# A change to a kernel

A Trainium2 kernel in raw Bass. Each change is traced through the code before it is run; then its result is given, and at the end why.

## The inputs

From the reference program:

~~~python
kernel_name = 'mk_dlrm_tower_d1_rec_r8_18ee69'
~~~

The reference program's inputs, by name, type and shape:

~~~text
dense_ctx: float32 [1024, 16]
ids: int32 [1024, 39]
tbl_0: float32 [12500, 16]
tbl_1: float32 [1250, 16]
tbl_2: float32 [12500, 16]
tbl_3: float32 [12500, 16]
tbl_4: float32 [12500, 16]
tbl_5: float32 [125000, 16]
tbl_6: float32 [1250, 16]
tbl_7: float32 [1250, 16]
tbl_8: float32 [1000, 16]
tbl_9: float32 [1000, 16]
tbl_10: float32 [12500, 16]
tbl_11: float32 [1250, 16]
tbl_12: float32 [1250, 16]
tbl_13: float32 [12500, 16]
tbl_14: float32 [12500, 16]
tbl_15: float32 [12500, 16]
tbl_16: float32 [12500, 16]
tbl_17: float32 [125000, 16]
tbl_18: float32 [125000, 16]
tbl_19: float32 [1000, 16]
tbl_20: float32 [1000, 16]
tbl_21: float32 [1250, 16]
tbl_22: float32 [1000, 16]
tbl_23: float32 [1000, 16]
tbl_24: float32 [12500, 16]
tbl_25: float32 [12500, 16]
tbl_26: float32 [125000, 16]
tbl_27: float32 [1250, 16]
tbl_28: float32 [12500, 16]
tbl_29: float32 [1250, 16]
tbl_30: float32 [1250, 16]
tbl_31: float32 [1250, 16]
tbl_32: float32 [125000, 16]
tbl_33: float32 [125000, 16]
tbl_34: float32 [12500, 16]
tbl_35: float32 [12500, 16]
tbl_36: float32 [125000, 16]
tbl_37: float32 [125000, 16]
tbl_38: float32 [12500, 16]
W_top1: float32 [400, 512]
b_top1: float32 [512]
W_top2: float32 [512, 256]
b_top2: float32 [256]
W_top3: float32 [256, 1]
L0_rec_f0: float32 [1521, 128]
L0_rec_f1: float32 [4992, 128]
L0_rec_f2: float32 [4992, 128]
~~~

## The kernel

This version passes the check below. Parts that the changes do not touch are left out, as marked.

~~~python
import concourse.bass as bass
from concourse import mybir
from contextlib import ExitStack
F32 = mybir.dt.float32
F32R = mybir.dt.float32r
I32 = mybir.dt.int32
ALU = mybir.AluOpType
ACT = mybir.ActivationFunctionType
AX = mybir.AxisListType
BATCH = 1024
FIELDS = 39
DIM = 16
CROSS = 128
DENSE = 16
HID1 = 512
HID2 = 256
DENSE3 = 64 + DENSE
TILE_B = 128
TILES = BATCH // TILE_B
TILE_COLS = TILE_B * DIM
GROUP_COLS = 512
GROUPS = TILE_COLS // GROUP_COLS
ROWS = 128
SLOTS = TILE_COLS // ROWS
SLOTS_G = SLOTS // GROUPS
SLOT_B = ROWS // DIM
SHIFTS = (FIELDS + 1) // 2
WHOLE = 6
CHUNKS = WHOLE + 1
PLACES = WHOLE + 1
COPIES = 128 // FIELDS
BLOCKS = tuple((i * FIELDS, min((i + 1) * FIELDS, 128), -WHOLE * i % FIELDS) for i in range(COPIES + 1))
REST_SHIFTS = 2
REST_RANGES = ((13, 21), (32, 42))
REST_LANES = tuple((REST_SHIFTS * sum(d - c for c, d in REST_RANGES[:r]), a, b) for r, (a, b) in enumerate(REST_RANGES))
REST = REST_SHIFTS * sum(b - a for a, b in REST_RANGES)
REST_FIRST = SHIFTS - REST_SHIFTS
SHIFT_PARTS = ((0, 2), (2, 4), (4, WHOLE))
SHIFT_DMAS = len(BLOCKS) + len(SHIFT_PARTS)
REST_DMAS = 2 * len(REST_RANGES)
UNITS = -(-FIELDS // 4)
RING = 5
VECTOR_UNITS = (2, 5, 8)
SCALAR_UNITS = tuple(u for u in range(UNITS) if u not in VECTOR_UNITS)
BY_VECTOR = CHUNKS
SPLIT_EVERY = 2
SPLIT = -(-CHUNKS // SPLIT_EVERY)
ODD = WHOLE // 2
PAIR_RING = 4
LANES = 4
TAKES = -(-FIELDS // LANES)
GROUP_B = GROUP_COLS // DIM
LAST_LANES = (FIELDS - (TAKES - 1) * LANES) * GROUP_B
EXTRA_TAKES = 4
STORED_ROWS = FIELDS * COPIES + EXTRA_TAKES * LANES
STORES = COPIES + 2
AHEAD = 3
TAKES_IN_PHASE = ((0, 1), (2, 3, 4, 5), (6, 7), (8, 9))
PRODUCTS_IN_PHASE = ((0, 1), (2, 3), (4, 6), (5,))
PRODUCT_ORDER = tuple(o for phase in PRODUCTS_IN_PHASE for o in phase)
FIRST_LAYER_AT_FIRST = {1: {4: 0, 6: 1, 8: 2}, 2: {0: 3, 1: 4, 2: 5, 4: 6}}
FIRST_LAYER_AT = ({4: 0, 7: 1}, {1: 2, 4: 3, 7: 4}, {2: 5, 4: 6}, {})
HIGH_X1_AT = (2, 6)
HIGH_ODD_AT = {(3, 3): 1, (0, 1): 3, (1, 6): 5}
LOW_ODD_AT = {(3, 4): 1, (0, 4): 3, (1, 4): 5}
# ... lines 66 to 69 left out
GRAM_AT = {i: ((i + 2) % SLOTS, 3) for i in range(SLOTS)} | {1: (4, 4), 2: (4, 8)}
COPY_GRAM_AT = {i: ((i + 2) % SLOTS, 6) for i in range(SLOTS)} | {0: (4, 1), 1: (4, 6), 2: (4, 9)}
THIRD_LAYER_FROM = (1, 8)
COPY_S3_AT = (3, 4)
X2_RING = 4
SPREAD_RING = 4
PAIRS = (FIELDS + 1) // 2
EMPTY_PLACE = FIELDS
def unit_fields(u):
    return 4 * u, min(4 * u + 4, FIELDS)
def chunk_rows(k):
    return 128 if k < WHOLE else REST
def chunk_pairs():
    pairs = {}
    for k in range(WHOLE):
        for a, b, start in BLOCKS:
            for p in range(a, b):
                pairs[p, k] = ((start + p - a) % FIELDS, (p + k) % FIELDS)
    for lane, a, b in REST_LANES:
        for c in range(REST_SHIFTS):
            for f in range(a, b):
                pairs[lane + c * (b - a) + f - a, WHOLE] = (f % FIELDS, (f + REST_FIRST + c) % FIELDS)
    return pairs
def cin_tower(nc, ids, bases, tables, ident, block_mask, w0a, w0b, w1, w2, dense_t, wt1, wt1d, bt1, wt2, bt2, wt3, out):
    with ExitStack() as ctx:
        def sb(name, shape, dt=F32):
            return ctx.enter_context(nc.sbuf_tensor(name, shape, dt))
        def bank(name):
            return ctx.enter_context(nc.psum_tensor(name, [128, 512], F32))
        def sem(name):
            return ctx.enter_context(nc.semaphore(name))
# ... lines 101 to 122 left out
        S = sb("S", [128, 3, BATCH])
# ... lines 124 to 126 left out
        rows = nc.dram_tensor("rows", (GROUPS, STORED_ROWS, GROUP_COLS), F32).ap()
        with nc.sbuf_tensor("moved", [128, 2 * PLACES + 2, GROUP_COLS], F32) as moved:
            shifted = moved[:, 0:2 * PLACES, :].rearrange("p (a k) n -> p a k n", a=2)
            rest = moved[0:REST, 2 * PLACES:2 * PLACES + 2, :]
        WT1h = sb("WT1h", [128, 3, HID1], F32R)
        WT1l = sb("WT1l", [128, 3, HID1], F32R)
        WT2h = sb("WT2h", [128, 2, 2 * HID2], F32R)
        WT2l = sb("WT2l", [128, 2, 2 * HID2], F32R)
        dense3 = (x1h[0:DENSE3, 0, :], x1l[0:DENSE3, 0, :])
        WT1d3 = pairs_h[0:DENSE3, 3, :]
        WT1d3_raw = sb("WT1d3_raw", [DENSE3, HID1])
        dense3_raw = sb("dense3_raw", [DENSE3, 2, BATCH // 2])
        WT1_raw = sb("WT1_raw", [128, 3, HID1])
        WT2_raw = WT1_raw[:, 0:2, :]
        S0h, S0l = pairs_h[:, 0:3, :], pairs_l[:, 0:3, :]
        Sh = (S0h, W1h[:, 0:3 * 512].rearrange("p (c n) -> p c n", c=3))
        Sl = (S0l, W1l[:, 0:3 * 512].rearrange("p (c n) -> p c n", c=3))
        hid1 = scaled[:, 0, 0:8, :, :].rearrange("p (k c) m j -> p k (c m j)", k=HID1 // 128)
        hid2 = scaled[:, 0, 8:12, :, :].rearrange("p (k c) m j -> p k (c m j)", k=HID2 // 128)
        hid1h = W1h[:, 3 * 512:3 * 512 + 2048].rearrange("p (k n) -> p k n", k=HID1 // 128)
        hid1l = W1l[:, 3 * 512:3 * 512 + 2048].rearrange("p (k n) -> p k n", k=HID1 // 128)
        y = x2[:, 0, 0:TILES]
        every, low_context, low_weights = slice(0, 128), slice(32, 32 + DENSE), slice(64, 64 + DENSE)
        SPLITS = ([(S[:, c, 0:512], Sh[0][:, c, :], Sl[0][:, c, :], every) for c in range(3)]
                  + [(WT1_raw[:, c, :], WT1h[:, c, :], WT1l[:, c, :], every) for c in range(3)]
                  + [(WT1d3_raw[:], WT1d3, WT1d3[low_weights, :], low_weights)]
                  + [(dense3_raw[:, 0, :], dense3[0], dense3[0][low_context, :], low_context)]
                  + [(WT2_raw[:, c, :], WT2h[:, c, :], WT2l[:, c, :], every) for c in range(2)]
                  + [(dense3_raw[:, 1, :], dense3[1], dense3[1][low_context, :], low_context)])
        SPLIT_HIGH_AT = {11: (0, 1), 12: (2, 3), 13: (4, 5, 6), 14: (7, 8), 15: (9, 10)}
        SPLIT_LOW_AT = ((12, 3), (12, 4), (13, 3), (13, 4), (14, 2), (14, 3), (14, 4), (15, 2))
        w0_a = shifted[0:128, 0, 0:CHUNKS, 0:CROSS]
        w0_b = shifted[0:128, 1, 0:CHUNKS, 0:CROSS]
        ring = [bank(f"ring{i}") for i in range(RING)]
        x1_ps = bank("x1_ps")
        misc_ps = bank("misc_ps")
        gram_ps = bank("gram_ps")
        weights_in = sem("weights_in")
        tower_in = sem("tower_in")
        tower2_in = sem("tower2_in")
        w1_in = sem("w1_in")
        w1_high = sem("w1_high")
        w1_low = sem("w1_low")
        w0_summed = sem("w0_summed")
        ones_set = sem("ones_set")
        empty_set = sem("empty_set")
        idx_in = sem("idx_in")
        idx_made = sem("idx_made")
        stored = sem("stored")
        gathered = [sem("gathered0"), sem("gathered1")]
        first_base_in = sem("first_base_in")
        rest_in = sem("rest_in")
        stacked_in = sem("stacked_in")
        first_shifted_in = [sem(f"first_shifted_in{k}") for k in range(len(SHIFT_PARTS))]
        shifted_in = [sem("shifted_in0"), sem("shifted_in1")]
        x0r_turned = sem("x0r_turned")
        x0r_copied = sem("x0r_copied")
        x0r_in = [[sem(f"x0r_in{p}_{j}") for j in range(SLOTS_G)] for p in range(2)]
        first_products = sem("first_products")
        products_made = sem("products_made")
# ... lines 187 to 199 left out
        spread_made = sem("spread_made")
        gram_made = sem("gram_made")
# ... lines 202 to 207 left out
        hid1_low = sem("hid1_low")
        tower_high = sem("tower_high")
        tower_low = sem("tower_low")
        sums_high = sem("sums_high")
        sums_low = sem("sums_low")
# ... lines 213 to 217 left out
        NS = len(SCALAR_UNITS)
        NV = len(VECTOR_UNITS)
        def product_made(n, o):
            if isinstance(n, int) and n == 0:
                return first_products, o + 1
            before = o if isinstance(n, int) and n == 1 else PRODUCT_ORDER.index(o)
            return products_made, (n - 1) * CHUNKS + before + 1
        def pair_place(g, o):
            return PAIR_RING if o == WHOLE else (WHOLE * (g % 2) + o) % PAIR_RING
        def place_used(n, o):
            if o == WHOLE:
                return pairs_used, n * CHUNKS
            if o >= PAIR_RING:
                return pairs_used, n * CHUNKS + o - PAIR_RING + 1
            return pairs_used, (n - 1) * CHUNKS + o + WHOLE - PAIR_RING + 1
        def product_parts(g, o):
            if o == WHOLE:
                return rest[:, 0, :], rest[:, 1, :]
            return shifted[:, g % 2, 0, :], shifted[:, g % 2, o + 1, :]
        def group_in(t, g):
            return shifted_in[g % 2], (t * (GROUPS // 2) + g // 2 + g % 2) * SHIFT_DMAS * 16
        def x0r_ready(t, g, j):
            if isinstance(t, int) and t == 0 and g < 2:
                return x0r_copied, g + 1
            return x0r_in[g % 2][j], (t * (GROUPS // 2) + g // 2) * 16
        def rows_gathered(t, g):
            return gathered[g % 2], (t * (GROUPS // 2) + g // 2 + 1) * TAKES * 16
        def scaled_before(u, slot):
            if u in VECTOR_UNITS:
                return vector_scaled, slot * NV + VECTOR_UNITS.index(u) + 1
            return scalar_scaled, slot * NS + SCALAR_UNITS.index(u) + 1
        def tiles(body):
            for t in range(TILES):
                body(t, t == 0, int(t < TILES - 1))
        def base_dma(eng, g, i, signal):
            a, b, start = BLOCKS[i]
            eng.dma_start(shifted[a:b, g % 2, 0, :], rows[g, start:start + b - a, :]).then_inc(signal, 16)
        def chunks_dma(eng, g, a, b, signal):
            eng.dma_start(shifted[:, g % 2, 1 + a:1 + b, :],
                          bass.AP(tensor=rows.tensor, offset=rows[g, a:a + 1, :].offset,
                                  ap=[[GROUP_COLS, 128], [GROUP_COLS, b - a], [1, GROUP_COLS]])
                          ).then_inc(signal, 16)
        def rest_dma(eng, g):
            for lane, a, b in REST_LANES:
                lanes = slice(lane, lane + REST_SHIFTS * (b - a))
                for side, first, step in ((0, a, 0), (1, a + REST_FIRST, GROUP_COLS)):
                    eng.dma_start(rest[lanes, side, :],
                                  bass.AP(tensor=rows.tensor, offset=rows[g, first:first + 1, :].offset,
                                          ap=[[step, REST_SHIFTS], [GROUP_COLS, b - a], [1, GROUP_COLS]])
                                  ).then_inc(rest_in, 16)
        block = ctx.enter_context(nc.Block())
        @block.sync
        def _(sp):
# ... lines 271 to 277 left out
            def store_group(t, g):
                n = t * GROUPS + g
                sp.wait_ge(*rows_gathered(t, g))
                p = g % 2
                whole = (TAKES - 1) * LANES
                part = rows[g, 0:COPIES * FIELDS, :].rearrange("(c f) n -> c f n", c=COPIES)
                for c in range(COPIES):
                    sp.dma_start(part[c, 0:whole, :].rearrange("(i q) (b d) -> (q b) i d", q=LANES, d=DIM),
                                 emb[:, p, 0:TAKES - 1, :]).then_inc(stored, 16)
                sp.dma_start(part[:, whole:FIELDS, :].rearrange("c q (b d) -> (q b) c d", d=DIM),
                             emb[0:LAST_LANES, p, TAKES - 1:TAKES, :].to_broadcast([LAST_LANES, COPIES, DIM])
                             ).then_inc(stored, 16)
                sp.dma_start(rows[g, COPIES * FIELDS:STORED_ROWS, :]
                             .rearrange("(i q) (b d) -> (q b) i d", q=LANES, d=DIM),
                             emb[:, p, 0:EXTRA_TAKES, :]).then_inc(stored, 16)
            def shift_group(t, g):
                n = t * GROUPS + g
                if isinstance(n, int) and n == 0:
# ... lines 296 to 300 left out
                    return
                if not (isinstance(n, int) and n < 2):
                    sp.wait_ge(pairs_used, (n - 1) * CHUNKS)
                    if isinstance(n, int) and n < 4:
                        sp.wait_ge(x0r_turned, n - 1)
                sp.wait_ge(stored, (n + 1) * STORES * 16)
                for i in range(len(BLOCKS)):
                    base_dma(sp, g, i, shifted_in[g % 2])
                for a, b in SHIFT_PARTS:
                    chunks_dma(sp, g, a, b, shifted_in[g % 2])
            def rest_group(t, g):
                n = t * GROUPS + g
                if isinstance(n, int) and n == 1:
                    sp.wait_ge(pairs_used, CHUNKS)
                else:
                    sp.wait_ge(stacked_in, (n - 1) * 2 * 16)
                rest_dma(sp, g)
            def stack_group(t, g):
                n = t * GROUPS + g
                sp.wait_ge(pairs_high, n * SPLIT)
                sp.dma_start(pairs_h[REST:2 * REST, PAIR_RING, :].bitcast(F32), pairs_h[0:REST, PAIR_RING, :].bitcast(F32)
                             ).then_inc(stacked_in, 16)
                sp.wait_ge(pairs_low, n * SPLIT)
                sp.dma_start(pairs_h[2 * REST:3 * REST, PAIR_RING, :].bitcast(F32), rest[:, 1, :]
                             ).then_inc(stacked_in, 16)
            def x0r_slots(t, g, slots):
                n = t * GROUPS + g
                if isinstance(n, int) and n < 2:
                    return
                for j in slots:
                    sp.wait_ge(gram_made, (n - 2) * SLOTS_G + j + 1)
                    sp.dma_start(x0r[:, g % 2, j, 0:FIELDS],
                                 rows[g, 0:FIELDS, j * ROWS:(j + 1) * ROWS].rearrange("f r -> r f"),
                                 allow_slow_non_contiguous=True
                                 ).then_inc(x0r_in[g % 2][j], 16)
            def side_rows(t, g, left):
                stack_group(t, g)
                x0r_slots(t, g, (1, 2, 3))
                if left:
                    rest_group(*((t, g + 1) if g + 1 < GROUPS else (t + 1, 0)))
            def body(t, first, left):
                for g in range(GROUPS):
                    if g:
                        if not first or g > 1:
                            x0r_slots(t, g - 1, (0,))
                    elif not first:
                        x0r_slots(t - 1, GROUPS - 1, (0,))
                    if not first:
                        for j in range(SLOTS_G):
                            sp.wait_ge(*x0r_ready(t - 1, g, j))
# ... lines 351 to 354 left out
                    if g:
                        if not first or g > 1:
                            side_rows(t, g - 1, True)
                    elif not first:
                        side_rows(t - 1, GROUPS - 1, True)
            tiles(body)
# ... lines 361 to 363 left out
            for dst, src in ((WT1_raw[:], wt1), (WT1d3_raw[:], wt1d), (dense3_raw[:], dense_t),
                             (BT1[:], bt1), (BT2[:], bt2), (WT3[:], wt3)):
                sp.dma_start(dst, src).then_inc(tower_in, 16)
            sp.wait_ge(tower_low, 5)
            sp.dma_start(WT2_raw, wt2).then_inc(tower2_in, 16)
            sp.wait_ge(y_copied, 1)
# ... lines 370 to 372 left out
        def _(pool):
            def make_idx(t, g):
                n = t * GROUPS + g
                pool.tensor_tensor(idx[:, g, :], all_ids[:, bass.ds(n, 1), :].rearrange("p n i -> p (n i)"),
                                   base[:], ALU.add).then_inc(idx_made, 1)
            def idx_free(t, g):
                n = t * GROUPS + g
                if not (isinstance(n, int) and n < GROUPS):
                    pool.wait_ge(*rows_gathered(t - 1, g))
            def emb_free(t, g):
                n = t * GROUPS + g
                pool.wait_ge(idx_made, n + 1)
                if not (isinstance(n, int) and n < 2):
                    pool.wait_ge(stored, (n - 1) * STORES * 16)
            def gather(g, takes):
                for i in takes:
                    lanes = 128 if i < TAKES - 1 else LAST_LANES
                    pool.indirect_dma_start(
                        emb[0:lanes, g % 2, i, :], None, tables,
                        bass.IndirectOffsetOnAxis(ap=idx[0:lanes, g, i:i + 1], axis=0)).then_inc(gathered[g % 2], 16)
            def make_product(t, g, o):
                n = t * GROUPS + g
                height = chunk_rows(o)
                if o == 0:
                    pool.wait_ge(*group_in(t, g))
                if o == WHOLE:
                    pool.wait_ge(rest_in, (n + 1) * REST_DMAS * 16)
                one, other = product_parts(g, o)
                pool.tensor_tensor(other[0:height, :], one[0:height, :], other[0:height, :], ALU.mult
                                   ).then_inc(products_made, 1)
            def pair_place_free(t, g, o):
                n = t * GROUPS + g
                pool.wait_ge(*product_made(n, o))
                if not (isinstance(n, int) and n < 2 and (o < PAIR_RING or o == WHOLE)):
                    pool.wait_ge(*place_used(n, o))
            def high_pair(g, o):
                height, q = chunk_rows(o), pair_place(g, o)
                pool.tensor_copy(pairs_h[0:height, q, :], product_parts(g, o)[1][0:height, :]).then_inc(pairs_high, 1)
            def low_pair(t, g, o):
                n = t * GROUPS + g
                height, q = chunk_rows(o), pair_place(g, o)
                product = product_parts(g, o)[1][0:height, :]
                low = product.bitcast(F32R) if o == WHOLE else pairs_l[0:height, q, :]
                pool.wait_ge(pairs_high, (n - 1) * SPLIT + o // SPLIT_EVERY + 1)
                pool.tensor_tensor(low, product, pairs_h[0:height, q, :].bitcast(F32), ALU.subtract).then_inc(pairs_low, 1)
            def make_spread(t, i):
                slot = t * SLOTS + i
                g, j = divmod(i, SLOTS_G)
                pool.wait_ge(*x0r_ready(t, g, j))
                if not isinstance(slot, int) or slot >= SPREAD_RING:
                    pool.wait_ge(gram_made, slot - SPREAD_RING + 1)
                pool.tensor_tensor(
                    spread[:, i % SPREAD_RING, :, :],
                    x0r[:, g % 2, j, :].unsqueeze(2).to_broadcast([128, FIELDS + 1, SLOT_B]),
                    mask[:].unsqueeze(1).to_broadcast([128, FIELDS + 1, SLOT_B]),
                    ALU.mult).then_inc(spread_made, 1)
            def split_high(numbers):
                for n in numbers:
                    if n == 0:
                        pool.wait_ge(pairs_used, TILES * GROUPS * CHUNKS)
                        pool.wait_ge(x1_low, 2 * TILES * GROUPS)
                        pool.wait_ge(s3_copied, TILES)
                    elif n == 3:
                        pool.wait_ge(tower_in, 6 * 16)
                        pool.wait_ge(unit_made, (TILES * SLOTS - SLOTS_G) * UNITS)
                    elif n == 8:
                        pool.wait_ge(tower2_in, 16)
                    whole, high = SPLITS[n][0:2]
                    pool.tensor_copy(high, whole).then_inc(tower_high, 1)
            pool.memset(x0r[:, :, :, FIELDS:FIELDS + 1], 1.0).then_inc(ones_set, 1)
            pool.memset(scaled[:, :, EMPTY_PLACE // 2, :, EMPTY_PLACE % 2], 0.0).then_inc(empty_set, 1)
            pool.wait_ge(idx_in, 32)
            make_idx(0, 0)
            emb_free(0, 0)
            gather(0, range(TAKES))
            for g in range(1, GROUPS):
                make_idx(0, g)
            for g in range(1, AHEAD):
                emb_free(0, g)
                gather(g, range(TAKES))
            for o in range(WHOLE):
                make_product(0, 1, o)
                if o % SPLIT_EVERY == 0:
                    pair_place_free(0, 1, o)
                    high_pair(1, o)
                    low_pair(0, 1, o)
            pool.wait_ge(weights_in, 64)
            pool.wait_ge(ones_set, 1)
            def body(t, first, left):
                for i in range(SLOTS):
                    g, phase = divmod(i, SLOTS_G)
                    ahead, ahead_phase = divmod(i + 6, SLOTS_G)
                    coming = g + AHEAD < GROUPS or left
                    tc, gc = t + (g + AHEAD) // GROUPS, (g + AHEAD) % GROUPS
                    later = g + AHEAD + 1 < GROUPS or left
                    tl, gl = t + (g + AHEAD + 1) // GROUPS, (g + AHEAD + 1) % GROUPS
                    made = PRODUCTS_IN_PHASE[ahead_phase] if (ahead < GROUPS or left) and not (first and ahead < 2) else ()
                    if first and (ahead, ahead_phase) == (1, 2):
                        made = (WHOLE,)
                    ta, ga = t + ahead // GROUPS, ahead % GROUPS
                    even = [o for o in made if o % SPLIT_EVERY == 0]
                    for o in made[0:1]:
                        make_product(ta, ga, o)
                        if o in even:
                            pair_place_free(ta, ga, o)
                    if coming and phase == 0:
                        emb_free(tc, gc)
                    if phase == 2 and later:
                        idx_free(tl, gl)
                    make_spread(t, i)
                    for o in even[0:1]:
                        high_pair(ga, o)
                    for o in made[1:2]:
                        make_product(ta, ga, o)
                    for o in even[1:2]:
                        pair_place_free(ta, ga, o)
                    for o in even[0:1]:
                        low_pair(ta, ga, o)
                    for o in even[1:2]:
                        high_pair(ga, o)
                        low_pair(ta, ga, o)
                    if coming:
                        gather(gc, TAKES_IN_PHASE[phase])
                    if phase == 2 and later:
                        make_idx(tl, gl)
                    if not left:
                        split_high(SPLIT_HIGH_AT.get(i, ()))
            tiles(body)
        @block.scalar
        def _(act):
            act.wait_ge(w1_in, 16)
            nc.scalar.activation(W1h[:], W2[:].rearrange("p f m -> p (f m)"), ACT.Copy).then_inc(w1_high, 1)
            act.wait_ge(w0_summed, 1)
            nc.scalar.activation(W0h[:], W0, ACT.Copy).then_inc(w0_high, 1)
            def copy_x0r(g):
                act.wait_ge(x0r_turned, g + 1)
                act.wait_ge(ones_set, 1)
                nc.scalar.activation(x0r[:, g, :, 0:FIELDS],
                                     misc_ps[:, 0:SLOTS_G * FIELDS].rearrange("p (j f) -> p j f", f=FIELDS),
                                     ACT.Copy).then_inc(x0r_copied, 1)
            def high_x1(t, g):
                n = t * GROUPS + g
                act.wait_ge(pairs_used, (n + 1) * CHUNKS)
                if not (isinstance(n, int) and n < 2):
                    act.wait_ge(unit_made, (n - 1) * SLOTS_G * UNITS)
                nc.scalar.activation(x1h[:, g % 2, :], x1_ps[:], ACT.Copy).then_inc(x1_high, 1)
            def high_odd(t, g, o):
                n = t * GROUPS + g
                act.wait_ge(*product_made(n, o))
                if not (isinstance(n, int) and n < 2 and o < PAIR_RING):
                    act.wait_ge(*place_used(n, o))
                nc.scalar.activation(pairs_h[:, pair_place(g, o), :], product_parts(g, o)[1], ACT.Copy
                                     ).then_inc(odd_high, 1)
            def scale_unit(t, i, u):
                slot = t * SLOTS + i
                g, j = divmod(i, SLOTS_G)
                a, b = unit_fields(u)
                act.wait_ge(unit_made, slot * UNITS + u + 1)
                for f in range(a, b):
                    pair, j2 = divmod(f, 2)
                    last = nc.scalar.activation(scaled[:, i % 2, pair, :, j2],
                                                ring[u % RING][:, (f - a) * CROSS:(f - a + 1) * CROSS],
                                                ACT.Copy, scale=x0r[:, g % 2, j, f:f + 1])
                last.then_inc(scalar_scaled, 1)
            def copy_gram(t, i):
                slot = t * SLOTS + i
                act.wait_ge(gram_made, slot + 1)
                if i == 0 and not (isinstance(t, int) and t == 0):
                    act.wait_ge(s3_copied, 2 * t)
                nc.scalar.activation(gram[:, :, i * SLOT_B:(i + 1) * SLOT_B],
                                     gram_ps[:, 0:(FIELDS + 1) * SLOT_B].rearrange("p (f b) -> p f b", b=SLOT_B),
                                     ACT.Copy).then_inc(gram_copied, 1)
            act.wait_ge(w0_summed, 1)
            act.wait_ge(stored, STORES * 16)
            for i in range(len(BLOCKS)):
                base_dma(act, 0, i, first_base_in)
            copy_x0r(0)
# ... lines 550 to 552 left out
            act.dma_start(W2[:], w2).then_inc(w1_in, 16)
            def body(t, first, left):
                for i in range(SLOTS):
                    g, j = divmod(i, SLOTS_G)
                    act.wait_ge(*x0r_ready(t, g, j))
                    if not (first and i < 2):
                        act.wait_ge(x2_summed, (t * SLOTS + i - 1) * 2)
                    for u in SCALAR_UNITS:
                        scale_unit(t, i, u)
                        for slot, place in COPY_GRAM_AT.items():
                            if place == (i, u) and slot + 2 < SLOTS:
                                copy_gram(t, slot)
                            elif place == (i, u) and not first:
                                copy_gram(t - 1, slot)
                        if first and (i, u) == COPY_X0R_AT:
                            copy_x0r(1)
                        if (j, u) in HIGH_ODD_AT:
                            o = HIGH_ODD_AT[j, u]
                            go = g + 1 + (j == 3)
                            if (go < GROUPS or left):
                                high_odd(t + go // GROUPS, go % GROUPS, o)
                        if HIGH_X1_AT == (j, u) and (g + 1 < GROUPS or left):
                            high_x1(t + (g + 1) // GROUPS, (g + 1) % GROUPS)
            tiles(body)
            for i in range(SLOTS - 2, SLOTS):
                copy_gram(TILES - 1, i)
            def hidden1(h):
                for k in range(HID1 // 128):
                    act.wait_ge(hid1_made, 4 * h + k + 1)
                    if h > 0:
                        act.wait_ge(hid1_low, k + 1)
                    nc.scalar.activation(hid1[:, k, :], ring[k][:], ACT.Relu, bias=BT1[:, k:k + 1]
                                         ).then_inc(hid1_copied, 1)
            def hidden2(h):
                for k in range(HID2 // 128):
                    act.wait_ge(hid2_made, 2 * h + k + 1)
                    if h > 0:
                        act.wait_ge(y_made, 1)
                    nc.scalar.activation(hid2[:, k, :], (x1_ps, ring[4])[k][:], ACT.Relu, bias=BT2[:, k:k + 1]
                                         ).then_inc(hid2_copied, 1)
            def high_sums(c, a, b):
                nc.scalar.activation(Sh[1][:, c, a - 512:b - 512], S[:, c, a:b], ACT.Copy).then_inc(sums_high, 1)
# ... lines 595 to 605 left out
            nc.scalar.activation(y, gram_ps[:, 0:TILES], ACT.Copy).then_inc(y_copied, 1)
        @block.vector
        def _(dve):
            dve.wait_ge(weights_in, 64)
            nc.vector.tensor_tensor(W0, w0_a, w0_b, ALU.add).then_inc(w0_summed, 1)
            dve.wait_ge(w1_high, 1)
            for u in range(UNITS):
                a, b = unit_fields(u)
                cols = slice(a * CROSS, b * CROSS)
                nc.vector.tensor_tensor(W1l[:, cols], W2[:, a:b, :].rearrange("p f m -> p (f m)"),
                                        W1h[:, cols].bitcast(F32), ALU.subtract).then_inc(w1_low, 1)
            dve.wait_ge(w0_high, 1)
            nc.vector.tensor_tensor(W0l[:], W0[:, 0:WHOLE, :], W0h[:, 0:WHOLE, :].bitcast(F32), ALU.subtract
                                    ).then_inc(w0_low, 1)
            nc.vector.tensor_tensor(W0h[0:REST, WHOLE, :], W0[0:REST, WHOLE, :], W0h[0:REST, WHOLE, :].bitcast(F32),
                                    ALU.subtract).then_inc(w0_low, 1)
            def make_products(g, numbers):
                for o in numbers:
                    if o == 0:
                        dve.wait_ge(first_base_in, len(BLOCKS) * 16)
                    for k, (a, b) in enumerate(SHIFT_PARTS):
                        if o == a:
                            dve.wait_ge(first_shifted_in[k], 16)
                    if o == WHOLE:
                        dve.wait_ge(rest_in, REST_DMAS * 16)
                    height = chunk_rows(o)
                    one, other = product_parts(g, o)
                    nc.vector.tensor_tensor(other[0:height, :], one[0:height, :], other[0:height, :], ALU.mult
                                            ).then_inc(first_products, 1)
            def low_x1(t, g):
                n = t * GROUPS + g
                dve.wait_ge(pairs_used, (n + 1) * CHUNKS)
                dve.wait_ge(x1_high, n + 1)
                nc.vector.tensor_tensor(x1l[:, g % 2, :], x1_ps[:], x1h[:, g % 2, :].bitcast(F32),
                                        ALU.subtract).then_inc(x1_low, 1)
            def low_odd(t, g, o):
                n = t * GROUPS + g
                dve.wait_ge(odd_high, (n - 1) * ODD + o // 2 + 1)
                q = pair_place(g, o)
                nc.vector.tensor_tensor(pairs_l[:, q, :], product_parts(g, o)[1], pairs_h[:, q, :].bitcast(F32),
                                        ALU.subtract).then_inc(odd_low, 1)
            def sum_x1(t, g):
                n = t * GROUPS + g
                nb = GROUP_COLS // DIM
                nc.vector.tensor_reduce(S[:, 0, bass.ds(n * nb, nb)],
                                        x1_ps[:].rearrange("p (b d) -> p b d", d=DIM), AX.X, ALU.add
                                        ).then_inc(x1_low, 1)
            def scale_unit(t, i, u):
                slot = t * SLOTS + i
                g, j = divmod(i, SLOTS_G)
                a, b = unit_fields(u)
                if u == VECTOR_UNITS[0] and not (isinstance(slot, int) and slot < 2):
                    dve.wait_ge(x2_summed, 2 * (slot - 1))
                dve.wait_ge(unit_made, slot * UNITS + u + 1)
                q = a // 2
                nc.vector.tensor_tensor(scaled[:, i % 2, q:q + 2, :, :].rearrange("p q m j -> p q j m"),
                                        ring[u % RING][:].rearrange("p (q j m) -> p q j m", q=2, j=2),
                                        x0r[:, g % 2, j, a:b].rearrange("p (q j) -> p q j", j=2).unsqueeze(3)
                                        .to_broadcast([128, 2, 2, CROSS]),
                                        ALU.mult).then_inc(vector_scaled, 1)
            def sum_x2(t, i, half):
                slot = t * SLOTS + i
                if half == 0:
                    if isinstance(slot, int) and slot == 0:
                        dve.wait_ge(empty_set, 1)
                    dve.wait_ge(scalar_scaled, (slot + 1) * NS)
                    dve.wait_ge(vector_scaled, (slot + 1) * NV)
                    if not isinstance(slot, int) or slot >= X2_RING:
                        dve.wait_ge(gram_made, slot - X2_RING + 1)
                cols = slice(64 * half, 64 * half + 64)
                nc.vector.tensor_reduce(x2[:, i % X2_RING, cols],
                                        scaled[:, i % 2, :, cols, :].rearrange("p q m j -> p m q j"),
                                        AX.XY, ALU.add
                                        ).then_inc(x2_summed, 1)
            def split_low(n):
                dve.wait_ge(tower_high, n + 1)
                whole, high, low, rows = SPLITS[n]
                nc.vector.tensor_tensor(low, whole[rows, :], high[rows, :].bitcast(F32), ALU.subtract
                                        ).then_inc(tower_low, 1)
            def copy_s3(t):
                dve.wait_ge(s3_made, t + 1)
                cols = bass.ds(t * TILE_B, TILE_B)
                nc.vector.tensor_copy(S[:, 2, cols], misc_ps[:, 0:TILE_B]).then_inc(s3_copied, 1)
                nc.vector.tensor_copy(S[:, 1, cols], gram[:, FIELDS, :]).then_inc(s3_copied, 1)
            make_products(0, range(CHUNKS))
            low_x1(0, 0)
            sum_x1(0, 0)
            low_odd(0, 1, 1)
            def body(t, first, left):
                for i in range(SLOTS):
                    g, j = divmod(i, SLOTS_G)
                    dve.wait_ge(*x0r_ready(t, g, j))
                    before = not (first and i == 0)
                    tb, ib = (t, i - 1) if i else (t - 1, SLOTS - 1)
                    for step in range(5):
                        if step in (0, 2, 4):
                            scale_unit(t, i, VECTOR_UNITS[step // 2])
                        elif before:
                            sum_x2(tb, ib, step // 2)
                        if (i, step) == COPY_S3_AT and not first:
                            copy_s3(t - 1)
                        if g + 1 < GROUPS or left:
                            if LOW_X1_AT == (j, step):
                                low_x1(t + (g + 1) // GROUPS, (g + 1) % GROUPS)
                            if SUM_X1_AT == (j, step):
                                sum_x1(t + (g + 1) // GROUPS, (g + 1) % GROUPS)
                        if (j, step) in LOW_ODD_AT:
                            go = g + 1 + (j == 3)
                            if go < GROUPS or left:
                                low_odd(t + go // GROUPS, go % GROUPS, LOW_ODD_AT[j, step])
                        if not left and (i, step) in SPLIT_LOW_AT:
                            split_low(SPLIT_LOW_AT.index((i, step)))
            tiles(body)
            sum_x2(TILES - 1, SLOTS - 1, 0)
            sum_x2(TILES - 1, SLOTS - 1, 1)
            for n in range(len(SPLIT_LOW_AT), len(SPLITS)):
                split_low(n)
            def split_hidden1(h):
                for k in range(HID1 // 128):
                    dve.wait_ge(hid1_copied, 4 * h + k + 1)
                    if h > 0:
                        dve.wait_ge(hid2_made, 2)
                    nc.vector.tensor_copy(hid1h[:, k, :], hid1[:, k, :]).then_inc(hid1_high, 1)
                    dve.wait_ge(hid1_high, 4 * h + k + 1)
                    nc.vector.tensor_tensor(hid1l[:, k, :], hid1[:, k, :], hid1h[:, k, :].bitcast(F32),
                                            ALU.subtract).then_inc(hid1_low, 1)
            def low_sums(n, c, a, b):
                dve.wait_ge(sums_high, n)
                nc.vector.tensor_tensor(Sl[1][:, c, a - 512:b - 512], S[:, c, a:b],
                                        Sh[1][:, c, a - 512:b - 512].bitcast(F32), ALU.subtract
                                        ).then_inc(sums_low, 1)
            dve.wait_ge(unit_made, TILES * SLOTS * UNITS)
            split_hidden1(0)
            low_sums(1, slice(0, 1), 512, BATCH)
            low_sums(2, slice(1, 3), 512, BATCH - TILE_B)
            copy_s3(TILES - 1)
            low_sums(3, slice(1, 3), BATCH - TILE_B, BATCH)
            split_hidden1(1)
        @block.tensor
        def _(pe):
            def ready_x0r(g):
                if g == 0:
                    pe.wait_ge(first_base_in, len(BLOCKS) * 16)
                else:
                    pe.wait_ge(*group_in(0, g))
                    pe.wait_ge(x0r_copied, g)
            def turn_x0r(g):
                for j in range(SLOTS_G):
                    mm = nc.tensor.transpose(misc_ps[:, j * FIELDS:(j + 1) * FIELDS],
                                             shifted[0:FIELDS, g, 0, j * ROWS:(j + 1) * ROWS],
                                             eye[0:FIELDS, 0:FIELDS])
                mm.then_inc(x0r_turned, 1)
            def first_layer(t, g, o):
                n = t * GROUPS + g
                if o == 0 and not (isinstance(n, int) and n == 0):
                    pe.wait_ge(x1_low, 2 * n)
                used = slice(0, chunk_rows(o))
# ... lines 763 to 783 left out
            def unit(t, i, u):
# ... lines 785 to 787 left out
                if u >= RING:
                    pe.wait_ge(*scaled_before(u - RING, slot))
                elif not (isinstance(slot, int) and slot == 0):
                    pe.wait_ge(*scaled_before(u + UNITS - RING, slot - 1))
                if isinstance(slot, int) and slot == 0:
# ... lines 793 to 803 left out
            def gram_slot(t, i):
                slot = t * SLOTS + i
                pe.wait_ge(x2_summed, 2 * (slot + 1))
                pe.wait_ge(spread_made, slot + 1)
                if not isinstance(slot, int) or slot > 0:
                    pe.wait_ge(gram_copied, slot)
                nc.tensor.matmul(gram_ps[:, 0:(FIELDS + 1) * SLOT_B], x2[:, i % X2_RING, :],
                                 spread[:, i % SPREAD_RING, :, :].rearrange("p f b -> p (f b)"),
                                 start=True, stop=True).then_inc(gram_made, 1)
# ... lines 813 to 825 left out
            def keep_warm(n):
                for _ in range(n):
                    nc.tensor.transpose(ring[4][:, 0:128], eye, eye)
# ... lines 829 to 834 left out
            for o in range(CHUNKS):
                first_layer(0, 0, o)
            def body(t, first, left):
                for i in range(SLOTS):
                    for u in range(UNITS):
# ... lines 840 to 844 left out
                        for slot, place in GRAM_AT.items():
                            if place == (i, u) and slot + 2 < SLOTS:
                                gram_slot(t, slot)
                            elif place == (i, u) and not first:
                                gram_slot(t - 1, slot)
                        g, j = divmod(i, SLOTS_G)
                        places = FIRST_LAYER_AT_FIRST.get(i, {}) if first and g == 0 else FIRST_LAYER_AT[j]
                        if u in places and (g + 1 < GROUPS or left):
                            first_layer(t + (g + 1) // GROUPS, (g + 1) % GROUPS, places[u])
                        f = 2 * (i * UNITS + u - THIRD_LAYER_FROM[0] * UNITS - THIRD_LAYER_FROM[1])
                        if not first and 0 <= f < FIELDS:
                            third_layer(t - 1, range(f, min(f + 2, FIELDS)))
            tiles(body)
            def three_passes(dst, wh, wl, xh, xl, start, stop):
                nc.tensor.matmul(dst, wh, xh, start=start, stop=False)
                nc.tensor.matmul(dst, wl, xh, start=False, stop=False)
                return nc.tensor.matmul(dst, wh, xl, start=False, stop=stop)
            def hidden1(h, k):
                rows = slice(128 * k, 128 * k + 128)
                if h == 0:
                    pe.wait_ge(*scaled_before(k + RING, TILES * SLOTS - 1))
                else:
                    pe.wait_ge(hid1_copied, k + 1)
                nc.tensor.matmul(ring[k][:], WT1d3[:, rows], dense3[h], start=True, stop=False)
                for c in range(3):
                    mm = three_passes(ring[k][:], WT1h[:, c, rows], WT1l[:, c, rows], Sh[h][:, c, :], Sl[h][:, c, :],
                                      False, c == 2)
                mm.then_inc(hid1_made, 1)
            def hidden2(h):
                for k in range(HID2 // 128):
                    if h > 0:
                        pe.wait_ge(hid2_copied, k + 1)
                    for c in range(HID1 // 128):
                        pe.wait_ge(hid1_low, 4 * h + c + 1)
                        cols = slice(256 * (c % 2) + 128 * k, 256 * (c % 2) + 128 * k + 128)
                        mm = three_passes((x1_ps, ring[4])[k][:], WT2h[:, c // 2, cols], WT2l[:, c // 2, cols],
                                          hid1h[:, c, :], hid1l[:, c, :], c == 0, c == HID1 // 128 - 1)
                    mm.then_inc(hid2_made, 1)
            def result(h):
                pe.wait_ge(hid2_copied, 2 * h + 2)
                for b in range(4):
                    for c in range(HID2 // 128):
                        mm = nc.tensor.matmul(gram_ps[:, 4 * h + b:4 * h + b + 1], hid2[:, c, 128 * b:128 * b + 128],
                                              WT3[:, c:c + 1], start=(c == 0), stop=(c == HID2 // 128 - 1))
                mm.then_inc(y_made, 1)
            pe.wait_ge(tower_low, len(SPLIT_LOW_AT))
            hidden1(0, 0)
            gram_slot(TILES - 1, SLOTS - 2)
            hidden1(0, 1)
            hidden1(0, 2)
            gram_slot(TILES - 1, SLOTS - 1)
            hidden1(0, 3)
            third_layer(TILES - 1, range(FIELDS))
            pe.wait_ge(tower_low, len(SPLITS))
            pe.wait_ge(scalar_scaled, TILES * SLOTS * NS)
            hidden2(0)
            pe.wait_ge(sums_low, 3)
            for k in range(4):
                hidden1(1, k)
            result(0)
            hidden2(1)
            result(1)
def kernel(**inputs):
    import numpy as np
    import concourse.bacc as bacc
    from concourse.bass_utils import run_bass_kernel_spmd
    a = {k: np.asarray(v) for k, v in inputs.items()}
    f0 = a["L0_rec_f0"].reshape(FIELDS, FIELDS, CROSS)
    w0 = np.zeros((2, 128, CHUNKS, CROSS), f0.dtype)
    placed = set()
    for (p, k), (one, other) in chunk_pairs().items():
        if frozenset((one, other)) in placed:
            continue
        placed.add(frozenset((one, other)))
        for lane in (p,) if k < WHOLE else (p, p + REST, p + 2 * REST):
# ... lines 920 to 922 left out
    def thrice(x):
        t = np.zeros((DENSE3, x.shape[1]), x.dtype)
        t[0:DENSE] = t[32:32 + DENSE] = t[64:64 + DENSE] = x
        return t
    def by_partition(x, width):
        return x.reshape(-1, 128, width).transpose(1, 0, 2)
# ... lines 929 to 952 left out
    aps = {k[3:]: nc.dram_tensor(k, v.shape, mybir.dt.from_np(v.dtype), kind="ExternalInput").ap()
           for k, v in arrays.items()}
    out = nc.dram_tensor("out_y", (128, TILES), F32, kind="ExternalOutput").ap()
# ... lines 956 to 959 left out
~~~

## The check

Each version is built for the chip and then run in the instruction-level simulator with its race detector on. The run must end, and the outputs must be finite and agree with the reference within bounds. A version can fail by a data race, a semaphore race, a deadlock, NaN or inf, wrong values, a read of memory that it has not written, or a refusal by the build. The simulator fills memory that was never written with NaN and refuses most reads of bytes that still belong to an earlier tile. The race detector takes semaphore waits and drains, with what follows from them, as order. Queue order serves between TensorE's matmuls and transposes, except in the row-tile case below; on another engine it does not order a compute instruction's write after an earlier compute instruction's read, whatever the distance. It also counts as data races, when nothing orders them, two engines on one PSUM bank and 32-partition quadrant, reads included; two matmuls from different row tiles of one tiling mode into one bank and quadrant; and two Pool instructions in which different Q7 cores both read or both write the same 16 partitions, the cores being counted from each operand's start partition. A wait on an engine's compute instruction covers its earlier compute instructions. Most reads of SBUF or PSUM bytes last written under another tensor's name are refused, padding included.

## Change 1, to the kernel above

~~~diff
--- before.py
+++ after.py
@@ -153,8 +153,8 @@
                   + [(dense3_raw[:, 0, :], dense3[0], dense3[0][low_context, :], low_context)]
                   + [(WT2_raw[:, c, :], WT2h[:, c, :], WT2l[:, c, :], every) for c in range(2)]
                   + [(dense3_raw[:, 1, :], dense3[1], dense3[1][low_context, :], low_context)])
-        SPLIT_HIGH_AT = {11: (0, 1), 12: (2, 3), 13: (4, 5, 6), 14: (7, 8), 15: (9, 10)}
-        SPLIT_LOW_AT = ((12, 3), (12, 4), (13, 3), (13, 4), (14, 2), (14, 3), (14, 4), (15, 2))
+        SPLIT_AT = {11: (0, 1), 12: (2, 3), 13: (4, 5, 6), 14: (7, 8), 15: (9, 10)}
+        FIRST_HALF_SPLITS = 8
         w0_a = shifted[0:128, 0, 0:CHUNKS, 0:CROSS]
         w0_b = shifted[0:128, 1, 0:CHUNKS, 0:CROSS]
         ring = [bank(f"ring{i}") for i in range(RING)]
@@ -426,7 +426,7 @@
                     x0r[:, g % 2, j, :].unsqueeze(2).to_broadcast([128, FIELDS + 1, SLOT_B]),
                     mask[:].unsqueeze(1).to_broadcast([128, FIELDS + 1, SLOT_B]),
                     ALU.mult).then_inc(spread_made, 1)
-            def split_high(numbers):
+            def split(numbers):
                 for n in numbers:
                     if n == 0:
                         pool.wait_ge(pairs_used, TILES * GROUPS * CHUNKS)
@@ -437,8 +437,12 @@
                         pool.wait_ge(unit_made, (TILES * SLOTS - SLOTS_G) * UNITS)
                     elif n == 8:
                         pool.wait_ge(tower2_in, 16)
-                    whole, high = SPLITS[n][0:2]
+                    whole, high, low, rows = SPLITS[n]
                     pool.tensor_copy(high, whole).then_inc(tower_high, 1)
+                    pool.wait_ge(tower_high, n + 1)
+                    pool.tensor_tensor(low, whole[rows, :], high[rows, :].bitcast(F32), ALU.subtract
+                                       ).then_inc(tower_low, 1)
+                    pool.wait_ge(tower_low, n + 1)
             pool.memset(x0r[:, :, :, FIELDS:FIELDS + 1], 1.0).then_inc(ones_set, 1)
             pool.memset(scaled[:, :, EMPTY_PLACE // 2, :, EMPTY_PLACE % 2], 0.0).then_inc(empty_set, 1)
             pool.wait_ge(idx_in, 32)
@@ -496,7 +500,7 @@
                     if phase == 2 and later:
                         make_idx(tl, gl)
                     if not left:
-                        split_high(SPLIT_HIGH_AT.get(i, ()))
+                        split(SPLIT_AT.get(i, ()))
             tiles(body)
         @block.scalar
         def _(act):
@@ -677,11 +681,6 @@
                                         scaled[:, i % 2, :, cols, :].rearrange("p q m j -> p m q j"),
                                         AX.XY, ALU.add
                                         ).then_inc(x2_summed, 1)
-            def split_low(n):
-                dve.wait_ge(tower_high, n + 1)
-                whole, high, low, rows = SPLITS[n]
-                nc.vector.tensor_tensor(low, whole[rows, :], high[rows, :].bitcast(F32), ALU.subtract
-                                        ).then_inc(tower_low, 1)
             def copy_s3(t):
                 dve.wait_ge(s3_made, t + 1)
                 cols = bass.ds(t * TILE_B, TILE_B)
@@ -713,13 +712,9 @@
                             go = g + 1 + (j == 3)
                             if go < GROUPS or left:
                                 low_odd(t + go // GROUPS, go % GROUPS, LOW_ODD_AT[j, step])
-                        if not left and (i, step) in SPLIT_LOW_AT:
-                            split_low(SPLIT_LOW_AT.index((i, step)))
             tiles(body)
             sum_x2(TILES - 1, SLOTS - 1, 0)
             sum_x2(TILES - 1, SLOTS - 1, 1)
-            for n in range(len(SPLIT_LOW_AT), len(SPLITS)):
-                split_low(n)
             def split_hidden1(h):
                 for k in range(HID1 // 128):
                     dve.wait_ge(hid1_copied, 4 * h + k + 1)
@@ -887,7 +882,7 @@
                         mm = nc.tensor.matmul(gram_ps[:, 4 * h + b:4 * h + b + 1], hid2[:, c, 128 * b:128 * b + 128],
                                               WT3[:, c:c + 1], start=(c == 0), stop=(c == HID2 // 128 - 1))
                 mm.then_inc(y_made, 1)
-            pe.wait_ge(tower_low, len(SPLIT_LOW_AT))
+            pe.wait_ge(tower_low, FIRST_HALF_SPLITS)
             hidden1(0, 0)
             gram_slot(TILES - 1, SLOTS - 2)
             hidden1(0, 1)
~~~

### Trace

1. The hunks in order.
 - Constants: `SPLIT_HIGH_AT` becomes `SPLIT_AT` with the same contents. `SPLIT_LOW_AT` (8 entries) becomes `FIRST_HALF_SPLITS = 8`.
 - Pool `split_high` becomes `split`. After each `tensor_copy` (tower_high) come a wait on tower_high, a subtract into `low` (tower_low) and a wait on tower_low.
 - The Pool loop calls `split(SPLIT_AT.get(i, ()))`.
 - Vector loses `split_low`, its calls in the body and its tail loop for n = 8 to 10, and with them the waits on tower_high.
 - TensorE waits for `FIRST_HALF_SPLITS` on tower_low.

2. Counts. `SPLITS` has 3+3+1+1+2+1 = 11 entries. `SPLIT_AT` lists 0,1 / 2,3 / 4,5,6 / 7,8 / 9,10, each index once and ascending, and only in tile 7 (`if not left`). tower_high and tower_low both end at 11. The waits are SP 5, TensorE 8 and TensorE 11, all reachable. Index 7 is `dense3[0]`, the last operand that `hidden1(0, ...)` needs, and its increment brings tower_low to 8.

3. Can different increments meet a wait? Pool is now the only engine that raises either semaphore. `pool.wait_ge(tower_high, n + 1)` follows copy n at once, and `pool.wait_ge(tower_low, n + 1)` stands before copy n+1. One increment of each is in flight at a time, so each wait has one meaning.

4. Is the subtract legal on Pool? Its operands are S, WT1_raw, WT1d3_raw, dense3_raw, pairs_h, pairs_l, x1h, x1l and the WT tensors, all SBUF, so the rule that GpSimd cannot touch PSUM is not involved. The form (fp32 minus a bitcast high part, F32R output) is the one `low_pair` issues on Pool. Shapes for n=6: `whole[64:80, :]`, `high[64:80, :]` and `WT1d3[64:80, :]` are all [16, 512]. For n=7 and n=10 they are rows 32:48, [16, 512]. For n=0: [128, 512] each. The local name `rows` shadows the DRAM tensor only inside `split`, which does not use that tensor.

5. Do Q7 cores cross? For n=6 the copy covers partitions 0 to 79, so partitions 64 to 79 belong to the fifth core from the operand's start. The subtract starts at 64, so its first core reads and rewrites those bytes. The Trainium skill's GPSIMD page says consecutive Pool instructions are no barrier between cores, and asks for a wait on the producer's semaphore. That wait is `pool.wait_ge(tower_high, n + 1)`. It covers the write-then-read, both reads of WT1d3_raw and both writes of pairs_h. The same wait serves n=7 and n=10, third core against first on partitions 32 to 47. After each subtract the tower_low wait closes the other side before the next copy.

6. New Pool writes of `pairs_l[:, 0:3, :]` for n = 0, 1, 2. The earlier writers are `low_pair` on Pool and `low_odd` on Vector, and TensorE is the reader. At n=0 Pool waits for pairs_used 8*4*7 = 224, after the last first-layer use. Does this also cover Vector's writes? Pool further waits for x1_low 64, raised by `sum_x1(7, 3)`. In Vector's program `low_x1(7, 3)` before it waits for pairs_used 224. The last `low_odd` for that group is o=5 at g=2, j=1, step 4, and its product feeds pairs_used. Parts of `first_layer` are left out, so its own wait is not visible. Place of `LOW_X1_AT`: left out as well, but group 31's x1 cannot be summed until its chunks are consumed. The write-after-write is ordered through these waits.

7. Are the sources ready? `S[:, c, 0:512]` holds tiles 0 to 3. x1_low 64 covers c=0. s3_copied counts two per tile, so `TILES` = 8 means four tiles of c=1 and c=2. Later `copy_s3` calls write columns from 512 up. WT1_raw, WT1d3_raw and dense3_raw wait for tower_in 96 at n=3. WT2_raw waits for tower2_in at n=8.

8. In-place parts in x1h and x1l. n=7 writes `x1h[0:80, 0, :]`, n=10 writes `x1l[0:80, 0, :]`. Index 0 was last used by g=2 of tile 7, slots 120 to 123. The wait at n=3 is unit_made (128-4)*10 = 1240, exactly through slot 123. Group 31 uses index 1. The subtracts touch rows inside what the copy already wrote, so no fresh reader is exposed.

9. SP reloads `WT2_raw`, which is `WT1_raw[:, 0:2, :]`, after tower_low 5. That is subtract n=4; n=3 and n=4 are the reads of c=0 and c=1, copies and subtracts alike finished. n=5 reads c=2, outside the reload.

10. Cycle check. Pool at i=14 stops at n=8 for tower2_in; SP issues that load after tower_low 5, given at i=13. Pool at i=12 waits for unit_made 1240; the gram slots placed before it reach only slot 9 of the tile, whose spreads are made. SP's last visible x0r wait is gram_made 29*4+4 = 120, also earlier. At i=12 and 13 Pool waits only on its own new increments. `make_spread(7, 15)` follows i=14's splits and depends on nothing TensorE holds behind tower_low: TensorE takes tower_low 8 before gram slots 126 and 127, and Pool raises it at i=14 before the n=8 wait. No loop appears.

11. What Vector order did tower_low carry? Formerly value 8 implied Vector up to (15, 2), and 11 implied all its x2 sums. Four users need checking.
 - `hidden1(0, k)` writes ring[k] after `scaled_before(k + RING, 127)`, units 5 to 8 of the last slot, vector or scalar as fits.
 - ScalarE writes hid1 over `scaled[:, 0, 0:8]`, read by sum_x2 of slot 126. ScalarE first runs `copy_gram(7, 15)`, which waits for gram_made 128; TensorE's gram_slot waits for x2_summed 256. All sums are complete.
 - `hidden2(0)` writes x1_ps, read earlier by Vector's `sum_x1`. It waits for hid1_low 1, a Vector increment after everything in the body. ring[4] has scalar_scaled 128*NS.
 - The tail `third_layer` writes misc_ps after `gram_slot(TILES - 1, SLOTS - 1)` in TensorE's queue, so x2_summed 256 already covers copy_s3(6).

12. Vector's lost tower_high waits: its later writes are hid1h, hid1l and Sl[1] in W1h and W1l, guarded by `dve.wait_ge(unit_made, TILES * SLOTS * UNITS)`. None of them is memory Pool touches in `split`. TensorE's reads of the low halves follow Pool's tower_low, which covers the high copies too.

13. Weighing. The arithmetic is unchanged, and each removed ordering has another carrier. The riskiest new access is the Pool subtract on partitions 64:80 and 32:48 across cores, closed by `pool.wait_ge(tower_high, n + 1)` and `pool.wait_ge(tower_low, n + 1)`. The forecast is that the version passes; the remaining doubt lies in left-out lines.

Verdict before the run: it passes the check (chance of passing: 90 in 100).

### Result

The version passed the check.

## Why change 1 passed

A near version failed with a data race:

~~~text
RaceCondition: Serialization hazard (Pool instruction with Q7 core 0 reading SBUF partitions 64-79 then Pool instruction with Q7 core 4 reading SBUF partitions 64-79): the earlier instruction is Pool instruction #964 and engine Pool is only synchronized with Pool instructions through #963 when the current instruction issues; two Q7 cores both reading, or both writing, the same 16 SBUF partitions at the same time can corrupt data and hang the Pool engine (seen on trn2 hardware). Make the Pool engine wait for the earlier instruction's completion before it issues the current one.
Earlier instruction:
[cut]
~~~

From that version to this one:

~~~diff
--- before.py
+++ after.py
@@ -443,4 +443,5 @@
                     pool.tensor_tensor(low, whole[rows, :], high[rows, :].bitcast(F32), ALU.subtract
                                        ).then_inc(tower_low, 1)
+                    pool.wait_ge(tower_low, n + 1)
             pool.memset(x0r[:, :, :, FIELDS:FIELDS + 1], 1.0).then_inc(ones_set, 1)
             pool.memset(scaled[:, :, EMPTY_PLACE // 2, :, EMPTY_PLACE % 2], 0.0).then_inc(empty_set, 1)
~~~

The new subtract for n=6 runs on Pool over `whole[rows, :]` with `rows` = 64:80. Its operand starts at partition 64, so Q7 core 0 reads partitions 64-79. A Pool instruction starting at partition 0 and reaching partition 79 uses core 4 there. The message states the rule: two cores must not both read, or both write, the same 16 partitions unless Pool waits for the earlier instruction.

`pool.wait_ge(tower_high, n + 1)` orders the copy before its subtract. The instruction after the subtract needs the added `pool.wait_ge(tower_low, n + 1)`. Without it, the near version's Pool was synchronized only through #963, likely the n=6 copy, while #964 is likely the n=6 subtract.

The message does not print the later instruction. `SPLIT_AT` puts n=6 last in 13: (4, 5, 6), so the next Pool instruction is `make_spread` at i=14. It reads `x0r` and `mask` over 128 partitions from 0, and is likely the pair. Its waits on `x0r_ready` and `gram_made` do not cover the subtract.

With the wait, every subtract is complete before the next Pool instruction. Without it, the n=7 subtract (start 32) before the n=8 copy would be exposed in the same way (not run alone).

On a chip. No chip run of this version is shown, and a pass in the simulator leaves that open.

The trace in hindsight. The forecast was right. Steps 3 and 5 decided it: they found the cores' overlap and the `tower_low` wait that closes it. Step 5 looked only to "the next copy"; after n=6 the neighbour is `make_spread` at i=14, covered by the same wait.

Step 10 is false in "At i=12 and 13 Pool waits only on its own new increments". `make_spread` also waits there for `x0r_ready` and for `gram_made` 121 and 122, and n=3 waits for `tower_in` 96 and `unit_made` 1240. These are reachable.

Step 12 is false in "its later writes are hid1h, hid1l and Sl[1]": `copy_s3(TILES - 1)` also writes S, columns 896 to 1023, which Pool's 0:512 reads do not touch.

Steps 6, 10 and 11 touched left-out lines; the pass settles their ordering and deadlock doubts for the simulator.

To carry over. When work on a partition slice that does not start at 0 moves to Pool, check the Pool instructions before it and those issued after it, not only the nearest, in the next loop trip too, for the same 16 partitions under another Q7 core, and find the completion wait on each side.
